# A change to a kernel

A Trainium2 kernel in raw Bass. Each change is traced through the code before it is run; then its result is given, and at the end why.

## The inputs

From the reference program:

~~~python
kernel_name = 'mk_adaln_attn_ffn_d1_seqx_r2_f6b2fd'
~~~

The reference program's inputs, by name, type and shape:

~~~text
x: float32 [8, 512, 512]
itok_B_0_30: int32 [8]
condB_zX: float32 [8]
condB_zY: float32 [8]
condB_zR: float32 [8]
L0_cond_weights: float32 [32, 512, 512]
L0_attn_time_maa_k: float32 [1, 1, 512]
L0_attn_time_maa_v: float32 [1, 1, 512]
L0_attn_time_maa_r: float32 [1, 1, 512]
L0_attn_time_maa_g: float32 [1, 1, 512]
L0_attn_time_decay: float32 [16, 1]
L0_attn_time_faaaa: float32 [16, 1]
L0_attn_Wr: float32 [512, 512]
L0_attn_Wk: float32 [512, 512]
L0_attn_Wv: float32 [512, 512]
L0_attn_Wg: float32 [512, 512]
L0_attn_Wo: float32 [512, 512]
L0_attn_ln_w: float32 [512]
L0_attn_ln_b: float32 [512]
L0_ffn_Wr: float32 [512, 8]
L0_ffn_br: float32 [8]
L0_ffn_W1: float32 [8, 512, 512]
L0_ffn_b1: float32 [8, 512]
L0_ffn_W2: float32 [8, 512, 512]
L0_ffn_b2: float32 [8, 512]
~~~

## The kernel

This version passes the check below. Parts that the changes do not touch are left out, as marked.

~~~python
from contextlib import ExitStack
import numpy as np
import concourse.bass as bass
from concourse import mybir
F32 = mybir.dt.float32
F32R = mybir.dt.float32r
I32 = mybir.dt.int32
ACT = mybir.ActivationFunctionType
ALU = mybir.AluOpType
AX = mybir.AxisListType
P = 128
B, T, D = 8, 512, 512
KT = D // P
H, N = 16, 32
G = P // N
E = 8
CAP = B * T // E
EW = D + 4
META_GATE, META_TOKEN = D, D + 1
TRASH_ROWS = 2 * CAP
# ... lines 21 to 27 stand in the diff
C_EOFF = C_PRI + E
C_TOK = C_EOFF + E
C_TRASH = C_TOK + KT
CW = C_TRASH + 2 * KT
def shape_constants():
# ... lines 33 to 36 left out
    parts = [p == q, p < q, p // N == q // N, np.maximum(q - p - 1, 0), q > p, q + 0 * p,
             P - 1 - p, one * (E - np.arange(E)), one * (CAP * np.arange(E)), B * T + KT * p + r,
             B * T + KT * p + r + 1, B * T + CAP + KT * p + r + 1]
# ... lines 40 to 42 left out
class Step:
    def __init__(self, reg, off):
        self.reg, self.off = reg, off
    def __sub__(self, k):
        return Step(self.reg, self.off - k)
    def __add__(self, k):
        return Step(self.reg, self.off + k)
    def at(self, per, k):
        return self.reg * per + (self.off * per + k)
    def exists(self):
        return not isinstance(self.reg, int) or 0 <= self.reg + self.off < B
    def index(self):
        return self.reg + self.off
def wait(eng, sem, value):
    if isinstance(value, int) and value <= 0:
        return
    eng.wait_ge(sem, value)
def build(nc, x, subj, zxyr, wcond, maa, wproj, wo, decay_heads, decay_rows, bonus, ln_wb, router_w,
# ... lines 61 to 63 left out
    with ctx:
        def sb(name, shape, dt=F32):
            return ctx.enter_context(nc.sbuf_tensor(name, shape, dt))
        def sb_a(name, shape, dt=F32):
            return attention_memory.enter_context(nc.sbuf_tensor(name, shape, dt))
        def sb_e(name, shape, dt=F32):
            return experts_memory.enter_context(nc.sbuf_tensor(name, shape, dt))
        def sem(name):
            return ctx.enter_context(nc.semaphore(name))
# ... lines 73 to 78 left out
        maa_sb = sb("maa_sb", [P, 4, KT])
# ... lines 80 to 85 left out
        zq = sb("zq", [P, 2, B])
        rw_sb = sb("rw_sb", [P, KT, E])
        rb_sb = sb("rb_sb", [P, E])
        subj_sb = sb("subj_sb", [1, B], I32)
# ... lines 90 to 93 left out
        trash = sb("trash", [P, KT])
        slot_i = sb("slot_i", [P, KT], I32)
        b1_sb = sb("b1_sb", [P, E, KT])
# ... lines 97 to 126 stand in the diff
        rows_sb = sb_e("rows_sb", [P, 2, KT * EW])
        w_hi = sb_e("w_hi", [P, 2, 2, KT, D], F32R)
        w_lo = sb_e("w_lo", [P, 2, 2, KT, D], F32R)
        xt_hi = sb_e("xt_hi", [P, KT, CAP], F32R)
        xt_lo = sb_e("xt_lo", [P, KT, CAP], F32R)
        ht = sb_e("ht", [P, KT, CAP])
        ht_hi = sb_e("ht_hi", [P, KT, CAP], F32R)
        ht_lo = sb_e("ht_lo", [P, KT, CAP], F32R)
        res = sb_e("res", [P, 2, KT, D])
        b2_sb = sb_e("b2_sb", [P, 2, D])
        experts_memory.close()
        bank = [ctx.enter_context(nc.psum_tensor(f"bank{i}", [P, 512], F32)) for i in range(8)]
        LOW, HIGH = bank[:4], bank[4:]
# ... lines 140 to 145 left out
        s_xw = sem("s_xw")
        s_wp = [sem(f"s_wp{i}") for i in range(5)]
# ... lines 148 to 154 left out
        s_cond = sem("s_cond")
# ... lines 156 to 159 left out
        s_log = sem("s_log")
        s_pre = sem("s_pre")
        s_sc = sem("s_sc")
        s_ktr = sem("s_ktr")
        s_kv = sem("s_kv")
# ... lines 165 to 170 stand in the diff
        s_sq = sem("s_sq")
        s_sd = sem("s_sd")
        s_aff = sem("s_aff")
# ... lines 174 to 180 stand in the diff
        s_nrm = sem("s_nrm")
        s_wv = sem("s_wv")
        s_x1 = sem("s_x1")
# ... lines 184 to 188 left out
        s_rbd = sem("s_rbd")
# ... lines 190 to 208 left out
        block = ctx.enter_context(nc.Block())
        N_ZERO = 16 * (E + 2)
        N_TAB = 2 + 2 * H + 3
        n_cst, n_cst2 = 6 * 16, 5 * 16
        def used_wait(eng, b, p, tt):
            if tt < KT - 1:
# ... lines 215 to 220 stand in the diff
            with eng.Fori(0, B - 3) as i:
                body(Step(i, 2))
            for b in range(B - 1, B + 2):
                body(Step(0, b))
        def load_weights(sp, t, e):
            n = t.index() * 2 + e
            sp.dma_start(w_raw[:, e, 0, :, :],
                         w1[bass.ds(n, 1)].rearrange("a (k p) f -> p (a k) f", p=P)).then_inc(s_we[e], 16)
            sp.dma_start(w_raw[:, e, 1, :, :],
                         w2[bass.ds(n, 1)].rearrange("a (k p) f -> p (a k) f", p=P)).then_inc(s_we[e], 16)
        def load_rows(sp, t, e):
            n = t.index() * 2 + e
            sp.dma_start(rows_sb[:, e, :],
                         slots[bass.ds(n * CAP, CAP)].rearrange("(p r) c -> p (r c)", r=KT)).then_inc(s_ein[e], 16)
            sp.dma_start(b2_sb[:, e, :], b2[bass.ds(n, 1)].to_broadcast([P, D])).then_inc(s_ein[e], 16)
        @block.sync
        def _(sp):
# ... lines 238 to 241 left out
            sp.dma_start(bonus_sb[:], bonus.to_broadcast([P, H])).then_inc(s_cst, 16)
            sp.dma_start(maa_sb[:], maa).then_inc(s_cst, 16)
            sp.dma_start(zs[:], zxyr.to_broadcast([P, 3, B])).then_inc(s_cst, 16)
# ... lines 245 to 254 stand in the diff
            sp.dma_start(rb_sb[:], router_b.to_broadcast([P, E])).then_inc(s_cst2, 16)
            sp.dma_start(b1_sb[:], b1).then_inc(s_cst2, 16)
# ... lines 257 to 265 stand in the diff
                    wait(sp, s_lv, (b - 2).at(4, 4))
                    wait(sp, s_lq, (b - 2).at(4, 4))
                    wait(sp, s_store, (b - 2).at(16, 16))
                    sp.dma_start(x1h[:, 1:KT + 1, :],
                                 x[bass.ds((b - 1).index(), 1)].rearrange("a (p r) t -> (a p) r t", r=KT)
                                 ).then_inc(s_resid, 16)
                    sp.wait_ge(s_x1, (b - 1).at(4, 4))
                    sp.dma_start(out[bass.ds((b - 1).index() * T, T)].rearrange("(p r) t -> p r t", r=KT),
                                 x1h[:, 1:KT + 1, :]).then_inc(s_store, 16)
                    for lo, hi in ((1, 113), (113, P)):
                        sp.dma_start(x1h[lo:hi, 0, :], x1h[lo - 1:hi - 1, KT, :]).then_inc(s_halo, 16)
                    for lo, hi in ((0, 112), (112, P - 1)):
# ... lines 278 to 291 stand in the diff
                        load_weights(sp, Step(0, 0), e)
                body(Step(0, b))
            sp.wait_ge(s_scat, 64 * B + N_ZERO)
            for e in range(2):
                load_rows(sp, Step(0, 0), e)
            with sp.Fori(0, E // 2 - 1) as i:
                for e in range(2):
                    sp.wait_ge(s_wlo, Step(i, 0).at(4, 2 * e + 2))
                    load_weights(sp, Step(i, 1), e)
                for e in range(2):
                    sp.wait_ge(s_etr, Step(i, 0).at(8, 4 * e + 4))
                    sp.wait_ge(s_tok, Step(i, 0).at(8, 4 * e + 4))
                    sp.wait_ge(s_b2, Step(i, 0).at(8, 4 * e + 4))
                    load_rows(sp, Step(i, 1), e)
# ... lines 306 to 334 stand in the diff
                        ins.then_inc(s_used, 1)
            def output_product(b):
                pe.wait_ge(s_wp[4], 16)
                pe.wait_ge(s_z, b.at(4, 4))
                for r in range(KT):
                    nxt = b + 1
                    if nxt.exists():
                        pe.wait_ge(s_pev, nxt.at(16, 4 * PR_ + r + 1))
                    else:
# ... lines 344 to 350 stand in the diff
                for k in range(KT):
                    if (b + 2).exists():
                        wait(pe, s_pev, (b + 2).at(16, 4 * PG_ + k + 1))
# ... lines 354 to 359 left out
                    for r in range(KT):
                        last = pe.transpose(HIGH[k][:, r * P:(r + 1) * P], du[:, r, k * P:(k + 1) * P], ident)
                    last.then_inc(s_dtr, 1)
# ... lines 363 to 367 left out
                for k in range(KT):
                    pe.wait_ge(s_dev, b.at(4, k + 1))
                    for r in range(KT):
                        last = pe.matmul(LOW[0][:, r * E:(r + 1) * E], dut[:, k % 2, r * P:(r + 1) * P],
# ... lines 372 to 374 left out
            def prefix(b):
# ... lines 376 to 378 left out
                pe.matmul(LOW[1][:, 0:E], tri, cnt[:], start=True, stop=False, skip_group_check=True)
                pe.matmul(LOW[1][:, E:2 * E], ones[:], cnt[:], start=False, stop=True,
                          skip_group_check=True).then_inc(s_pre, 1)
            def scores(b, c):
                for g in range(KT):
# ... lines 384 to 386 left out
                        pe.wait_ge(s_dev, (b - 2).at(4, g + 1))
                    else:
                        pe.wait_ge(s_pev, b.at(16, 4 * PG_ + g + 1))
# ... lines 390 to 396 stand in the diff
                    wait(pe, s_st, b.at(5, (1, 2)[c - 1]))
                elif (b - 1).exists():
                    pe.wait_ge(s_x1, (b - 1).at(4, 3))
                else:
                    pe.wait_ge(s_pev, b.at(16, 4 * PR_ + 3))
            def k_transpose(b, c):
                bank_of_state(b, c)
                for g in range(KT):
                    last = pe.transpose(LOW[2][:, g * P:(g + 1) * P], kr[:, 0, g, c * P:(c + 1) * P], ident)
                last.then_inc(s_ktr, 1)
            def state_product(b, c):
                pe.wait_ge(s_kdec, b.at(3, c + 1))
                for g in range(KT):
                    last = pe.matmul(LOW[2][:, g * P:(g + 1) * P], kdec[:, g * P:(g + 1) * P],
# ... lines 411 to 421 left out
            def from_state(b, c):
# ... lines 423 to 425 left out
                for g in range(KT):
                    last = pe.matmul(LOW[c % 2][:, g * P:(g + 1) * P], state[:, c % 2, g, :], rdec[:, c % 2, g, :],
                                     start=g == 0, stop=False, skip_group_check=True)
                last.then_inc(s_inter, 1)
            def from_scores(b, c):
                if c == 0:
                    bank_of_y(b, 0)
                for g in range(KT):
                    pe.wait_ge(s_mask, b.at(16, 4 * c + g + 1))
                    for i in range(G):
                        h0 = g * P + i * N
                        last = pe.matmul(LOW[c % 2][i * N:(i + 1) * N, g * P:(g + 1) * P], v_sb[:, c, h0:h0 + N],
# ... lines 438 to 443 left out
            def cond_bank(b, m):
                if m > 0:
                    pe.wait_ge(s_hev, (b + 1).at(4, m))
                elif (b - 1).exists():
                    pe.wait_ge(s_x1, (b - 1).at(4, 4))
                else:
                    pe.wait_ge(s_pev, b.at(16, 4 * PR_ + 4))
            def body(b):
# ... lines 452 to 471 left out
                if b.exists():
                    project(b, PK_, LOW, free_k)
                    project(b, PR_, LOW, free_r)
                if (b - 1).exists():
                    output_product(b - 1)
                if b.exists():
                    project(b, PG_, HIGH, free_g)
                if (b - 2).exists():
                    logits(b - 2)
                if not b.exists():
                    if (b - 2).exists():
# ... lines 483 to 488 stand in the diff
                    if c > 0:
# ... lines 490 to 496 stand in the diff
                        variance(b, c - 1)
                    if c < KT - 1:
# ... lines 499 to 502 left out
            for m in range(KT):
                if m == 0:
                    pe.wait_ge(s_cst, n_cst)
# ... lines 506 to 515 stand in the diff
                for k in range(KT):
                    if not first:
                        pe.wait_ge(s_relu, t.at(16, 8 * (e - 1) + 2 * k + 2))
                    for r in range(KT):
                        last = pe.transpose(LOW[k][:, r * P:(r + 1) * P], rows[:, r, k * P:(k + 1) * P], ident)
                    last.then_inc(s_etr, 1)
            def e_up(t, e):
                pe.wait_ge(s_wlo, t.at(4, 2 * e + 1))
                pe.wait_ge(s_xlo, t.at(8, 4 * e + 4))
                for k in range(KT):
                    for m in range(KT):
                        ins = split_product(LOW[m][:], w_hi[:, e, 0, k, m * P:(m + 1) * P],
# ... lines 528 to 531 left out
            def e_down(t, e, part, first):
                if part == 0:
                    pe.wait_ge(s_wlo, t.at(4, 2 * e + 2))
                for m in (2 * part, 2 * part + 1):
                    pe.wait_ge(s_hlo, t.at(8, 4 * e + m + 1))
                    for r in range(KT):
                        if m == 0 and not first:
                            pe.wait_ge(s_b2, t.at(8, 4 * (e - 1) + r + 1))
                        ins = split_product(HIGH[r][:], ht_hi[:, m, r * P:(r + 1) * P],
# ... lines 541 to 562 left out
        def _(act):
# ... lines 564 to 571 left out
            for g in range(KT):
                act.activation(rpow[:, g, :], cst[:, C_Q:C_Q + P], ACT.Exp,
                               scale=rate_p[:, 1, g:g + 1]).then_inc(s_exp, 1)
            act.activation(wpow[:], rate_p[:, 1, :], ACT.Exp, scale=float(P)).then_inc(s_exp, 1)
            def h_evac(b, m, src):
                if m == 0:
                    wait(act, s_mix, (b - 1).at(16, 16))
                act.wait_ge(s_cond, b.at(4, m + 1))
                act.activation(hs[:, m, 1:T + 1], src[:], ACT.Copy).then_inc(s_hev, 1)
            def w_high(t, e, w):
# ... lines 582 to 590 stand in the diff
                    if m == 0:
                        if p == PV_:
# ... lines 593 to 598 stand in the diff
                        act.activation(zt[:, m, :].rearrange("p (r q) -> p r q", r=KT),
                                       banks[m][:].rearrange("p (q r) -> p r q", r=KT), ACT.Gelu).then_inc(s_pev, 1)
                    else:
                        o = v_sb[:, m, :] if p == PV_ else kr[:, p - PK_, m, :]
                        act.activation(o, banks[m][:], ACT.Copy).then_inc(s_pev, 1)
# ... lines 604 to 609 stand in the diff
                act.wait_ge(s_tab, N_TAB)
                act.activation(lq[:, r % 2, :], x1h[:, r + 1, :], ACT.Identity, bias=zq[:, 1, bass.ds(b.index(), 1)],
                               scale=zq[:, 0, bass.ds(b.index(), 1)]).then_inc(s_lq, 1)
            def du_evac(b):
                for k in range(KT):
                    act.wait_ge(s_dtr, b.at(4, k + 1))
                    if k >= 2:
# ... lines 617 to 654 stand in the diff
                    act.wait_ge(s_z, b.at(4, c - 1))
                else:
                    wait(act, s_z, b.at(4, c - 2 + 1))
                act.activation(yc[:, c % 2, :], LOW[c % 2][:], ACT.Copy).then_inc(s_sq, 1)
                wait(act, s_nrm, b.at(8, 2 * c))
                act.activation(sq[:], LOW[c % 2][:], ACT.Square).then_inc(s_sq, 1)
            def deviation(b, c):
                act.wait_ge(s_var, b.at(4, c + 1))
                act.activation(sq[:], LOW[c % 2][:], ACT.Sqrt, bias=eps[:]).then_inc(s_sd, 1)
                act.wait_ge(s_nrm, b.at(8, 2 * c + 2))
                for g in range(KT):
                    y = yc[:, c % 2, g * P:(g + 1) * P]
                    act.activation(y, y, ACT.Identity, bias=lnwb[:, 1, g:g + 1], scale=lnwb[:, 0, g:g + 1]).then_inc(s_aff, 1)
            attention_bodies(act, body)
            def e_evac(t, e):
                for k in range(KT):
                    act.wait_ge(s_etr, t.at(8, 4 * e + k + 1))
                    act.activation(xt_hi[:, k, :], LOW[k][:], ACT.Copy).then_inc(s_xhi, 1)
# ... lines 673 to 701 left out
        def _(dve):
# ... lines 703 to 711 left out
            dve.tensor_scalar(rate_h[:, 1, :], rate_h[:, 0, :], HUGE_RATE, -1.0, ALU.min, ALU.mult).then_inc(s_tab, 1)
            dve.tensor_scalar(rate_p[:, 1, :], rate_p[:, 0, :], HUGE_RATE, -1.0, ALU.min, ALU.mult).then_inc(s_tab, 1)
            for h in range(H):
                d = decay[:, h // G, h % G, :]
                dve.wait_ge(s_exp, 2 + h + 1)
                dve.tensor_tensor(d, d, cst[:, C_GT:C_GT + P], ALU.mult).then_inc(s_tab, 1)
            for h in range(H):
                d = decay[:, h // G, h % G, :]
                dve.wait_ge(s_tab, 2 + h + 1)
                dve.scalar_tensor_tensor(d, ident, bonus_sb[:, h:h + 1], d, ALU.mult, ALU.add).then_inc(s_tab, 1)
            n_tab = N_TAB - 3
            dve.tensor_scalar(zq[:, 0, :], zs[:, 2, :], -1.0, None, ALU.mult).then_inc(s_tab, 1)
# ... lines 724 to 744 stand in the diff
                dve.tensor_tensor(lqr, lqr, y, ALU.mult).then_inc(s_lap, 1)
                dve.wait_ge(s_lap, b.at(20, 5 * r + 3))
                dve.scalar_tensor_tensor(lqr, lhr, zs[:, 0, bass.ds(s, 1)], lqr, ALU.mult, ALU.add).then_inc(s_lap, 1)
                dve.wait_ge(s_lap, b.at(20, 5 * r + 4))
                dve.wait_ge(s_lv, b.at(4, r + 1))
                dve.scalar_tensor_tensor(du[:, r, 0:D], lvr, zs[:, 1, bass.ds(s, 1)], lqr, ALU.mult,
                                         ALU.add).then_inc(s_lap, 1)
            def residual(b):
                dve.wait_ge(s_resid, b.at(16, 16))
                for r in range(KT):
                    dve.wait_ge(s_o, b.at(4, r + 1))
                    dve.tensor_tensor(x1h[:, r + 1, :], LOW[r][:], x1h[:, r + 1, :], ALU.add).then_inc(s_x1, 1)
# ... lines 757 to 760 left out
            def router(b, part):
# ... lines 762 to 769 left out
                mx, cm, se, gate, pn, en, keep, slot = (rs[:, i, :] for i in range(8))
# ... lines 771 to 815 left out
                a = step(dve.tensor_tensor(slot, slot, keep, ALU.mult))
                after(a)
                dve.wait_ge(s_scat, b.at(64, N_ZERO))
                a = step(dve.tensor_tensor(slot_i[:], slot, trash[:], ALU.add))
                assert a == 24
                step(dve.tensor_scalar(du[:, :, META_TOKEN], trash[:], 1.0 - B * T, None, ALU.add))
                after(25)
                step(dve.tensor_scalar(trash[:], trash[:], float(T), None, ALU.add))
                step(dve.tensor_copy(du[:, :, META_GATE], gate))
                for r in range(KT):
                    step(dve.tensor_scalar(du[:, r, 0:D], du[:, r, 0:D], gate[:, r:r + 1], None, ALU.mult))
# ... lines 827 to 839 stand in the diff
                    dve.wait_ge(s_pv, b.at(16, 4 * (c - 1) + i + 1))
                else:
                    wait(dve, s_pv, b.at(16, i - 3))
                dve.tensor_tensor(att[:, i, :], HIGH[i][:], decay[:, i, :, :].rearrange("p h q -> p (h q)"),
                                  ALU.mult).then_inc(s_mask, 1)
            def k_decay(b, c):
                dve.wait_ge(s_ktr, b.at(3, c + 1))
                wait(dve, s_kv, b.at(3, c))
                dve.tensor_tensor(kdec[:].rearrange("p (h n) -> p h n", n=N), LOW[2][:].rearrange("p (h n) -> p h n", n=N),
                                  kpow[:].unsqueeze(2).to_broadcast([P, H, N]), ALU.mult).then_inc(s_kdec, 1)
            def state_step(b, c):
# ... lines 851 to 857 left out
                if c:
                    dve.wait_ge(s_st, b.at(5, 2 * c))
                    dve.wait_ge(s_wst, b.at(2, c))
                    dst = state[:, (c + 1) % 2, :, :].rearrange("p g q -> p (g q)")
                    dve.tensor_tensor(dst, st_new[:], st_old[:], ALU.add).then_inc(s_st, 1)
            def w_low(t, e, w):
                dve.wait_ge(s_whi, t.at(4, 2 * e + w + 1))
                dve.tensor_tensor(w_lo[:, e, w, :, :], w_raw[:, e, w, :, :], w_hi[:, e, w, :, :].bitcast(F32),
                                  ALU.subtract).then_inc(s_wlo, 1)
            def divide(b, c):
                dve.wait_ge(s_sd, b.at(4, c + 1))
                dve.reciprocal(sq[:], sq[:]).then_inc(s_nrm, 1)
# ... lines 870 to 925 stand in the diff
                dve.wait_ge(s_ein[e], t.at(32, 32))
                wait(dve, s_add[e], t.at(64, 0))
                dve.tensor_scalar(tok_f[:, e, :], rows[:, :, META_TOKEN], 0.0, None, ALU.is_equal).then_inc(s_tok, 1)
                dve.wait_ge(s_tok, t.at(8, 4 * e + 1))
                dve.tensor_tensor(tok_f[:, e, :], tok_f[:, e, :],
                                  cst[:, C_TRASH + e * KT:C_TRASH + (e + 1) * KT], ALU.mult).then_inc(s_tok, 1)
                dve.tensor_copy(gate_e[:, e, :], rows[:, :, META_GATE]).then_inc(s_tok, 1)
                dve.wait_ge(s_tok, t.at(8, 4 * e + 3))
                dve.scalar_tensor_tensor(tok_i[:, e, :], tok_f[:, e, :], -1.0, rows[:, :, META_TOKEN], ALU.add,
                                         ALU.add).then_inc(s_tok, 1)
# ... lines 936 to 968 left out
            with dve.Fori(0, E // 2 - 2) as i:
                pair(Step(i, 1), False)
            pair(Step(0, E // 2 - 1), True)
        @block.gpsimd
        def _(pool):
# ... lines 974 to 976 left out
            for e in range(2):
                at = B * T + e * CAP
                pool.dma_start(out[at:at + CAP].rearrange("(p r) c -> p r c", r=KT), du[:, :, 0:D]).then_inc(s_scat, 16)
            pool.wait_ge(s_cst2, n_cst2)
# ... lines 981 to 991 stand in the diff
                    wait(pool, s_inter, b.at(3, 0))
                pool.tensor_tensor(rdec[:, c % 2, :, :], kr[:, 1, :, c * P:(c + 1) * P], rpow[:], ALU.mult).then_inc(s_rdec, 1)
            def state_decay(b, c):
                pool.wait_ge(s_st, b.at(5, 2 * c - 1))
                pool.tensor_tensor(st_old[:].rearrange("p (g q) -> p g q", g=KT), state[:, c % 2, :, :],
                                   wpow[:].unsqueeze(2).to_broadcast([P, KT, P]), ALU.mult).then_inc(s_wst, 1)
            def z_product(b, c):
                pool.wait_ge(s_aff, b.at(16, 4 * c + 4))
                pool.wait_ge(s_pev, b.at(16, 16))
                q = P // KT
                z = zt[:].rearrange("p g (r q) -> p g r q", r=KT)[:, :, :, c * q:(c + 1) * q]
                pool.tensor_tensor(z, yc[:, c % 2, :].rearrange("p (g q r) -> p g r q", g=KT, r=KT), z,
                                   ALU.mult).then_inc(s_z, 1)
            def scatter(b):
                pool.wait_ge(s_rt, b.at(NR, NR))
                pool.sem_inc(s_pool_on, 1)
                pool.wait_ge(s_scat, N_ZERO)
                for r in range(KT):
                    pool.indirect_dma_start(slots, bass.IndirectOffsetOnAxis(slot_i[:, r:r + 1], 0),
                                            du[:, r, :], None).then_inc(s_scat, 16)
            def body(b):
                if (b - 2).exists():
                    for r in range(KT):
                        vertical(b - 2, r)
                if b.exists():
                    r_decay(b, 1)
                    r_decay(b, 2)
                if (b - 2).exists():
                    scatter(b - 2)
                if b.exists():
                    state_decay(b, 1)
                    z_product(b, 0)
                    r_decay(b, 3)
                    state_decay(b, 2)
                    for c in range(1, KT):
                        z_product(b, c)
            attention_bodies(pool, body)
            def add_rows(t, e):
                pool.wait_ge(s_tok, t.at(8, 4 * e + 4))
                for r in range(KT):
                    pool.wait_ge(s_gate, t.at(8, 4 * e + r + 1))
                    pool.sem_inc(s_pool_on, 1)
                    pool.wait_ge(s_store, 16 * B)
                    pool.indirect_dma_start(out, bass.IndirectOffsetOnAxis(tok_i[:, e, r:r + 1], 0),
                                            res[:, e, r, :], None, compute_op=ALU.add).then_inc(s_add[e], 16)
            with pool.Fori(0, E // 2) as i:
                for e in range(2):
                    add_rows(Step(i, 0), e)
# ... lines 1040 to 1079 left out
~~~

## The check

Each version is built for the chip and then run in the instruction-level simulator with its race detector on. The run must end, and the outputs must be finite and agree with the reference within bounds. A version can fail by a data race, a semaphore race, a deadlock, NaN or inf, wrong values, a read of memory that it has not written, or a refusal by the build. The simulator fills memory that was never written with NaN and refuses most reads of bytes that still belong to an earlier tile. The race detector takes semaphore waits and drains, with what follows from them, as order. Queue order serves between TensorE's matmuls and transposes, except in the row-tile case below; on another engine it does not order a compute instruction's write after an earlier compute instruction's read, whatever the distance. It also counts as data races, when nothing orders them, two engines on one PSUM bank and 32-partition quadrant, reads included; two matmuls from different row tiles of one tiling mode into one bank and quadrant; and two Pool instructions in which different Q7 cores both read or both write the same 16 partitions, the cores being counted from each operand's start partition. A wait on an engine's compute instruction covers its earlier compute instructions. Most reads of SBUF or PSUM bytes last written under another tensor's name are refused, padding included.

## Change 1, to the kernel above

~~~diff
--- before.py
+++ after.py
@@ -21,7 +21,7 @@
 GN_EPS = 1e-5 * 64
 HUGE_RATE = 1e30
 PV_, PK_, PR_, PG_ = range(4)
-RING = 8
+RING = 4
 C_ID, C_TRI, C_BLK, C_LAG, C_GT, C_Q = (128 * i for i in range(6))
 C_TAIL = 6 * 128
 C_PRI = C_TAIL + 1
@@ -97,30 +97,35 @@
         tok_f = sb("tok_f", [P, 2, KT])
         tok_i = sb("tok_i", [P, 2, KT], I32)
         gate_e = sb("gate_e", [P, 2, KT])
-        wts = sb_a("wts", [P, 5, KT, D])
-        xw = sb_a("xw", [P, 2, KT * EW])
+        p_hi = sb_a("p_hi", [P, 4, KT, D], F32R)
+        p_lo = sb_a("p_lo", [P, 4, KT, D], F32R)
+        wo_sb = sb_a("wo_sb", [P, KT, D])
+        with ExitStack() as overlaid:
+            xw = overlaid.enter_context(nc.sbuf_tensor("xw", [P, 2, KT, T], F32))
+        mix_hi = sb_a("mix_hi", [P, RING, T], F32R)
+        mix_lo = sb_a("mix_lo", [P, RING, T], F32R)
         hs = sb_a("hs", [P, KT, T + 1])
-        mix = sb_a("mix", [P, RING, T])
         kr = sb_a("kr", [P, 2, KT, T])
         v_sb = sb_a("v_sb", [P, KT, D])
+        att = sb_a("att", [P, KT, G * P])
         decay = sb_a("decay", [P, KT, G, P])
-        att = sb_a("att", [P, KT, G * P])
-        rbd = sb_a("rbd", [P, 2, KT, G, P])
+        rbd = sb_a("rbd", [P, KT, G, P])
         rdec = sb_a("rdec", [P, 2, KT, P])
         kdec = sb_a("kdec", [P, D])
         state = sb_a("state", [P, 2, KT, P])
         st_new = kdec
         st_old = sb_a("st_old", [P, D])
+        mixed = (kdec, st_old)
         zt = sb_a("zt", [P, KT, T])
         yc = sb_a("yc", [P, 2, D])
         sq = sb_a("sq", [P, D])
         x1h = sb_a("x1h", [P, KT + 2, D])
         du = sb_a("du", [P, KT, EW])
-        lh = sb_a("lh", [P, 2, D])
-        lv = sb_a("lv", [P, 2, D])
-        lq = sb_a("lq", [P, 2, D])
+        rpow = sb_a("rpow", [P, KT, P])
+        lv, lq = att[:, 0:2, :], att[:, 2:4, :]
+        lh = rdec[:].rearrange("p c g q -> p c (g q)")
         dut = lh
-        rpow = sb_a("rpow", [P, KT, P])
+        p_raw = (att[:], zt[:], x1h[:, 0:KT, :], kr[:, 1, :, :])
         attention_memory.close()
         w_raw = sb_e("w_raw", [P, 2, 2, KT, D])
         sb_e("o_weights", [P, KT, D])
@@ -165,6 +170,8 @@
         s_inter = sem("s_inter")
         s_pv = sem("s_pv")
         s_var = sem("s_var")
+        s_phi = sem("s_phi")
+        s_mhi = sem("s_mhi")
         s_pev = sem("s_pev")
         s_hev = sem("s_hev")
         s_dev = sem("s_dev")
@@ -174,7 +181,9 @@
         s_lq = sem("s_lq")
         s_rex = sem("s_rex")
         s_diff = sem("s_diff")
+        s_mixed = sem("s_mixed")
         s_mix = sem("s_mix")
+        s_plo = sem("s_plo")
         s_mask = sem("s_mask")
         s_kdec = sem("s_kdec")
         s_st = sem("s_st")
@@ -215,6 +224,9 @@
                 wait(eng, s_used, b.at(12, 3 * p + tt + 1))
             else:
                 wait(eng, s_proj, b.at(16, 4 * p + 4))
+        def after_attention(eng, b):
+            if b.exists():
+                eng.wait_ge(s_pv, b.at(16, 16))
         def attention_bodies(eng, body):
             for b in range(2):
                 body(Step(0, b))
@@ -245,10 +257,13 @@
             sp.wait_ge(s_subj, 16)
             def load_xw(b):
                 s = sp.value_load(subj_sb[0:1, bass.ds(b.index(), 1)], min_val=0, max_val=wcond.shape[0] - 1)
-                sp.dma_start(xw[:, 0, 0:KT * T],
-                             x[bass.ds(b.index(), 1)].rearrange("a (p r) t -> (a p) (r t)", r=KT)).then_inc(s_xw, 16)
-                sp.dma_start(xw[:, 1, 0:KT * T],
-                             wcond[bass.ds(s, 1)].rearrange("a (p r) t -> (a p) (r t)", r=KT)).then_inc(s_xw, 16)
+                xs = x[bass.ds(b.index(), 1)].rearrange("a (p r) t -> (a p) r t", r=KT)
+                ws = wcond[bass.ds(s, 1)].rearrange("a (p r) t -> (a p) r t", r=KT)
+                for r in range(KT):
+                    if (b - 1).exists():
+                        used_wait(sp, b - 1, PG_, r)
+                    sp.dma_start(xw[:, 0, r, :], xs[:, r, :]).then_inc(s_xw, 16)
+                    sp.dma_start(xw[:, 1, r, :], ws[:, r, :]).then_inc(s_xw, 16)
             load_xw(Step(0, 0))
             sp.dma_start(lnwb[:], ln_wb).then_inc(s_cst2, 16)
             sp.dma_start(rw_sb[:], router_w.rearrange("(k p) e -> p k e", p=P)).then_inc(s_cst2, 16)
@@ -257,9 +272,9 @@
             sp.dma_start(trash[:], consts[:, C_TOK:C_TOK + KT]).then_inc(s_cst2, 16)
             for p in range(5):
                 src = wproj[p] if p < 4 else wo
-                sp.dma_start(wts[:, p, :, :], src.rearrange("(k p) o -> p k o", p=P)).then_inc(s_wp[p], 16)
-            sp.wait_ge(s_cond, 4)
-            load_xw(Step(0, 1))
+                dst = p_raw[p] if p < 4 else wo_sb[:]
+                sp.dma_start(dst, src.rearrange("(k p) o -> p k o", p=P)).then_inc(s_wp[p], 16)
+            sp.wait_ge(s_plo, PR_ + 1)
             def body(b):
                 if (b - 1).exists():
                     wait(sp, s_lap, (b - 2).at(20, 20))
@@ -278,14 +293,13 @@
                         sp.dma_start(x1h[lo:hi, KT + 1, :], x1h[lo + 1:hi + 1, 1, :]).then_inc(s_halo, 16)
                     sp.dma_start(x1h[0:1, 0, :], x1h[0:1, 2, :]).then_inc(s_halo, 16)
                     sp.dma_start(x1h[P - 1:P, KT + 1, :], x1h[P - 1:P, KT - 1, :]).then_inc(s_halo, 16)
-                if (b + 2).exists():
-                    sp.wait_ge(s_cond, (b + 1).at(4, 4))
-                    load_xw(b + 2)
+                if b.exists() and (b + 1).exists():
+                    load_xw(b + 1)
             for b in range(2):
                 body(Step(0, b))
-            with sp.Fori(0, B - 4) as i:
+            with sp.Fori(0, B - 3) as i:
                 body(Step(i, 2))
-            for b in range(B - 2, B + 2):
+            for b in range(B - 1, B + 2):
                 if b == B:
                     sp.wait_ge(s_proj, 16 * B)
                     for e in range(2):
@@ -306,29 +320,30 @@
             sp.wait_ge(s_store, 16 * B)
         @block.tensor
         def _(pe):
+            def split_product(dst, lhs_hi, lhs_lo, rhs_hi, rhs_lo, start, stop):
+                pe.matmul(dst, lhs_hi, rhs_hi, start=start, stop=False)
+                pe.matmul(dst, lhs_hi, rhs_lo, start=False, stop=False)
+                return pe.matmul(dst, lhs_lo, rhs_hi, start=False, stop=stop)
             def cond_tile(b, m, dst):
-                xv = xw[:, 0, 0:KT * T].rearrange("p (r t) -> p r t", r=KT)
-                wv = xw[:, 1, 0:KT * T].rearrange("p (r t) -> p r t", r=KT)
                 if m == 0:
-                    pe.wait_ge(s_xw, b.at(32, 32))
+                    pe.wait_ge(s_xw, b.at(128, 128))
                 for r in range(KT):
-                    last = pe.matmul(dst[:], xv[:, r, m * P:(m + 1) * P], wv[:, r, :], start=r == 0, stop=r == KT - 1)
+                    last = pe.matmul(dst[:], xw[:, 0, r, m * P:(m + 1) * P], xw[:, 1, r, :], start=r == 0, stop=r == KT - 1)
                 last.then_inc(s_cond, 1)
             def project(b, p, banks, free):
-                wait(pe, s_wp[p], 16)
-                if p == PV_:
-                    pe.wait_ge(s_wv, 3)
+                pe.wait_ge(s_plo, p + 1)
                 for tt in range(KT):
                     pe.wait_ge(s_mix, b.at(16, 4 * p + tt + 1))
-                    mx = mix[:, (4 * p + tt) % RING, :]
+                    j = (4 * p + tt) % RING
                     for m in range(KT):
                         if tt == 0:
                             free(m)
+                        ms = slice(m * P, (m + 1) * P)
                         if p == PV_:
-                            lhs, rhs = mx[:, m * P:(m + 1) * P], wts[:, p, tt, :]
+                            operands = (mix_hi[:, j, ms], mix_lo[:, j, ms], p_hi[:, p, tt, :], p_lo[:, p, tt, :])
                         else:
-                            lhs, rhs = wts[:, p, tt, m * P:(m + 1) * P], mx
-                        ins = pe.matmul(banks[m][:], lhs, rhs, start=tt == 0, stop=tt == KT - 1)
+                            operands = (p_hi[:, p, tt, ms], p_lo[:, p, tt, ms], mix_hi[:, j, :], mix_lo[:, j, :])
+                        ins = split_product(banks[m][:], *operands, tt == 0, tt == KT - 1)
                         if tt == KT - 1:
                             ins.then_inc(s_proj, 1)
                     if tt < KT - 1:
@@ -344,7 +359,7 @@
                         wait(pe, s_sd, b.at(4, 4))
                         wait(pe, s_st, b.at(5, 5))
                     for k in range(KT):
-                        last = pe.matmul(LOW[r][:], zt[:, k, r * P:(r + 1) * P], wts[:, 4, k, :],
+                        last = pe.matmul(LOW[r][:], zt[:, k, r * P:(r + 1) * P], wo_sb[:, k, :],
                                          start=k == 0, stop=k == KT - 1)
                     last.then_inc(s_o, 1)
             def logits(b):
@@ -390,7 +405,7 @@
                     if g == 0:
                         pe.wait_ge(s_rbd, b.at(16, 4 * c + 4))
                     pe.matmul(HIGH[g][:], kr[:, 0, g, c * P:(c + 1) * P],
-                              rbd[:, c % 2, g, :, :].rearrange("p i q -> p (i q)"), start=True,
+                              rbd[:, g, :, :].rearrange("p i q -> p (i q)"), start=True,
                               stop=True).then_inc(s_sc, 1)
             def bank_of_state(b, c):
                 if c > 0:
@@ -483,6 +498,9 @@
                         prefix(b - 2)
                     return
                 for c in range(KT):
+                    if c == KT - 1 and (b + 1).exists():
+                        cond_bank(b, c)
+                        cond_tile(b + 1, c, LOW[3])
                     scores(b, c)
                     if c < KT - 1:
                         k_transpose(b, c)
@@ -490,7 +508,7 @@
                         from_scores(b, c - 1)
                     elif (b - 2).exists():
                         prefix(b - 2)
-                    if (b + 1).exists():
+                    if c < KT - 1 and (b + 1).exists():
                         cond_bank(b, c)
                         cond_tile(b + 1, c, LOW[3])
                     if c > 0:
@@ -506,10 +524,6 @@
                     pe.wait_ge(s_init, 2)
                 cond_tile(Step(0, 0), m, LOW[m])
             attention_bodies(pe, body)
-            def split_product(dst, lhs_hi, lhs_lo, rhs_hi, rhs_lo, start, stop):
-                pe.matmul(dst, lhs_hi, rhs_hi, start=start, stop=False)
-                pe.matmul(dst, lhs_hi, rhs_lo, start=False, stop=False)
-                return pe.matmul(dst, lhs_lo, rhs_hi, start=False, stop=stop)
             def e_transpose(t, e, first):
                 pe.wait_ge(s_ein[e], t.at(32, 32))
                 rows = rows_sb[:, e, :].rearrange("p (r c) -> p r c", r=KT)
@@ -582,9 +596,27 @@
                 if w == 0:
                     act.wait_ge(s_we[e], t.at(32, 32))
                 act.activation(w_hi[:, e, w, :, :], w_raw[:, e, w, :, :], ACT.Copy).then_inc(s_whi, 1)
+            def mix_high(b, t):
+                j = t - RING
+                if t == 0:
+                    act.wait_ge(s_cond, b.at(4, 4))
+                used_wait(act, b if j >= 0 else b - 1, (j % 16) // 4, j % 4)
+                act.wait_ge(s_mixed, b.at(16, t + 1))
+                act.activation(mix_hi[:, t % RING, :], mixed[t % 2][:], ACT.Copy).then_inc(s_mhi, 1)
+            def p_high(p):
+                if p == PV_:
+                    act.wait_ge(s_wv, 3)
+                else:
+                    act.wait_ge(s_wp[p], 16)
+                act.activation(p_hi[:, p, :, :], p_raw[p], ACT.Copy).then_inc(s_phi, 1)
+            p_high(PV_)
             act.wait_ge(s_init, 2)
             for m in range(KT):
                 h_evac(Step(0, 0), m, LOW[m])
+            for t in range(KT):
+                mix_high(Step(0, 0), t)
+            for p in (PK_, PR_, PG_):
+                p_high(p)
             def proj_evac(b, p, banks):
                 for m in range(KT):
                     act.wait_ge(s_proj, b.at(16, 4 * p + m + 1))
@@ -593,6 +625,7 @@
                             wait(act, s_pv, b.at(16, 0))
                         if p == PR_:
                             wait(act, s_rbd, b.at(16, 0))
+                            act.wait_ge(s_plo, PG_ + 1)
                         if p == PG_:
                             wait(act, s_o, b.at(4, 0))
                     if p == PG_:
@@ -604,6 +637,7 @@
             def lap_factor(b, r):
                 if r == 0:
                     act.wait_ge(s_x1, b.at(4, 4))
+                    after_attention(act, b + 1)
                 if r >= 2:
                     act.wait_ge(s_lap, b.at(20, 5 * (r - 2) + 5))
                 act.sem_inc(s_act_on, 1)
@@ -617,38 +651,60 @@
                         act.wait_ge(s_log, b.at(4, k - 1))
                     act.activation(dut[:, k % 2, :], HIGH[k][:], ACT.Copy).then_inc(s_dev, 1)
             def body(b):
-                if b.exists():
+                now, before, last = b.exists(), (b - 1).exists(), (b - 2).exists()
+                if last:
+                    lap_factor(b - 2, 0)
+                    lap_factor(b - 2, 1)
+                if now:
+                    mix_high(b, 4)
+                    mix_high(b, 5)
                     proj_evac(b, PV_, HIGH)
-                if (b - 1).exists():
+                if before:
                     deviation(b - 1, KT - 1)
-                if not b.exists() and (b - 1).exists():
+                if not now and before:
                     act.wait_ge(s_pv, 16 * B)
                     for e in range(2):
                         for w in range(2):
                             w_high(Step(0, 0), e, w)
-                if (b - 2).exists():
-                    lap_factor(b - 2, 0)
-                    lap_factor(b - 2, 1)
-                if b.exists():
+                if now:
+                    mix_high(b, 6)
+                    mix_high(b, 7)
+                if last:
+                    lap_factor(b - 2, 2)
+                if now:
+                    mix_high(b, 8)
                     proj_evac(b, PK_, LOW)
-                if (b - 2).exists():
-                    lap_factor(b - 2, 2)
+                    mix_high(b, 9)
+                if last:
                     lap_factor(b - 2, 3)
-                if b.exists():
+                if now:
+                    mix_high(b, 10)
+                    mix_high(b, 11)
                     proj_evac(b, PR_, LOW)
+                    for t in range(12, 16):
+                        mix_high(b, t)
                     proj_evac(b, PG_, HIGH)
                 if (b - 2).exists():
                     du_evac(b - 2)
                     act.wait_ge(s_rt, (b - 2).at(NR, 3))
                     act.activation(lg[:, 2, :, :], lg[:, 1, :, :], ACT.Exp).then_inc(s_rex, 1)
                 if b.exists():
-                    for c in range(KT + 1):
+                    for c in range(KT):
+                        if c == KT - 1 and (b + 1).exists():
+                            h_evac(b + 1, c, LOW[3])
+                            mix_high(b + 1, 0)
                         if c > 0:
                             squares(b, c - 1)
-                        if c < KT and (b + 1).exists():
+                        if c < KT - 1 and (b + 1).exists():
                             h_evac(b + 1, c, LOW[3])
-                        if 0 < c < KT:
+                        if c == KT - 1 and (b + 1).exists():
+                            mix_high(b + 1, 1)
+                        if c > 0:
                             deviation(b, c - 1)
+                    if (b + 1).exists():
+                        mix_high(b + 1, 2)
+                        mix_high(b + 1, 3)
+                    squares(b, KT - 1)
             def squares(b, c):
                 act.wait_ge(s_pv, b.at(16, 4 * c + 4))
                 if c >= 2:
@@ -724,21 +780,29 @@
             dve.tensor_tensor(zq[:, 1, :], zs[:, 0, :], zs[:, 1, :], ALU.add).then_inc(s_tab, 1)
             dve.wait_ge(s_tab, n_tab + 2)
             dve.scalar_tensor_tensor(zq[:, 1, :], zq[:, 1, :], -2.0, zs[:, 2, :], ALU.mult, ALU.add).then_inc(s_tab, 1)
-            def mixing(b, p):
-                for tt in range(KT):
-                    j = 4 * p + tt - RING
-                    m = mix[:, (4 * p + tt) % RING, :]
-                    if p == PV_:
-                        dve.wait_ge(s_hev, b.at(4, tt + 1))
-                    used_wait(dve, b if j >= 0 else b - 1, (j % 16) // 4, j % 4)
-                    dve.tensor_tensor(m, hs[:, tt, 0:T], hs[:, tt, 1:T + 1], ALU.subtract).then_inc(s_diff, 1)
-                    dve.wait_ge(s_diff, b.at(16, 4 * p + tt + 1))
-                    dve.scalar_tensor_tensor(m, m, maa_sb[:, p, tt:tt + 1], hs[:, tt, 1:T + 1],
-                                             ALU.mult, ALU.add).then_inc(s_mix, 1)
+            def mixed_tile(b, t):
+                p, tt = t // 4, t % 4
+                m = mixed[t % 2][:]
+                if p == PV_:
+                    dve.wait_ge(s_hev, b.at(4, tt + 1))
+                dve.tensor_tensor(m, hs[:, tt, 0:T], hs[:, tt, 1:T + 1], ALU.subtract).then_inc(s_diff, 1)
+                dve.wait_ge(s_diff, b.at(16, t + 1))
+                dve.scalar_tensor_tensor(m, m, maa_sb[:, p, tt:tt + 1], hs[:, tt, 1:T + 1],
+                                         ALU.mult, ALU.add).then_inc(s_mixed, 1)
+            def mixed_low(b, t):
+                dve.wait_ge(s_mhi, b.at(16, t + 1))
+                dve.tensor_tensor(mix_lo[:, t % RING, :], mixed[t % 2][:], mix_hi[:, t % RING, :].bitcast(F32),
+                                  ALU.subtract).then_inc(s_mix, 1)
+            def p_low(p):
+                dve.wait_ge(s_phi, p + 1)
+                dve.tensor_tensor(p_lo[:, p, :, :], p_raw[p], p_hi[:, p, :, :].bitcast(F32),
+                                  ALU.subtract).then_inc(s_plo, 1)
             def laplacian(b, r):
                 y = x1h[:, r + 1, :]
                 s = b.index()
                 lhr, lvr, lqr = lh[:, r % 2, :], lv[:, r % 2, :], lq[:, r % 2, :]
+                if r == 0:
+                    after_attention(dve, b + 1)
                 dve.tensor_tensor(lhr[:, 1:D - 1], y[:, 0:D - 2], y[:, 2:D], ALU.add).then_inc(s_lap, 1)
                 dve.tensor_scalar(lhr[:, 0:D:D - 1], y[:, 1:D - 1:D - 3], 2.0, None, ALU.mult).then_inc(s_lap, 1)
                 dve.wait_ge(s_lq, b.at(4, r + 1))
@@ -827,13 +891,10 @@
                 assert n[0] == NR
             def r_spread(b, c):
                 dve.wait_ge(s_pev, b.at(16, 12))
-                if c >= 2:
-                    dve.wait_ge(s_sc, b.at(16, 4 * (c - 2) + 4))
-                else:
-                    wait(dve, s_sc, b.at(16, 4 * (c - 2) + 4))
+                wait(dve, s_sc, b.at(16, 4 * c))
                 for i in range(G):
                     hp = slice(i * N, (i + 1) * N)
-                    dve.tensor_copy(rbd[hp, c % 2, :, i, :], kr[hp, 1, :, c * P:(c + 1) * P]).then_inc(s_rbd, 1)
+                    dve.tensor_copy(rbd[hp, :, i, :], kr[hp, 1, :, c * P:(c + 1) * P]).then_inc(s_rbd, 1)
             def mask(b, c, i):
                 dve.wait_ge(s_sc, b.at(16, 4 * c + i + 1))
                 if c > 0:
@@ -870,56 +931,70 @@
                 dve.wait_ge(s_nrm, b.at(8, 2 * c + 1))
                 dve.tensor_tensor(yc[:, c % 2, :], yc[:, c % 2, :], sq[:], ALU.mult).then_inc(s_nrm, 1)
             def body(b):
-                if (b - 2).exists():
+                now, before, last = b.exists(), (b - 1).exists(), (b - 2).exists()
+                if last:
                     dve.wait_ge(s_halo, (b - 2).at(96, 96))
                     dve.wait_ge(s_scat, (b - 2).at(64, N_ZERO))
-                for p in (PK_, PR_, PG_):
-                    if b.exists():
-                        mixing(b, p)
-                    if p == PK_ and (b - 1).exists():
+                for t in range(4, 16):
+                    if now:
+                        mixed_tile(b, t)
+                    if last and t in (4, 5, 9, 11):
+                        laplacian(b - 2, (4, 5, 9, 11).index(t))
+                    if t == 7 and before:
                         divide(b - 1, KT - 1)
-                    if (b - 2).exists():
-                        laplacian(b - 2, p - 1)
-                if (b - 2).exists():
-                    laplacian(b - 2, 3)
-                if b.exists():
+                    if now:
+                        mixed_low(b, t)
+                if now:
                     r_spread(b, 0)
-                    r_spread(b, 1)
-                if (b - 1).exists():
+                if before:
                     residual(b - 1)
-                if (b - 2).exists():
+                if last:
                     router(b - 2, 0)
-                if not b.exists() and (b - 1).exists():
+                if not now and before:
                     for e in range(2):
                         for w in range(2):
                             w_low(Step(0, 0), e, w)
-                if not b.exists():
+                if not now:
                     router(b - 2, 1)
                     return
                 for c in range(KT):
+                    v_mix = c == KT - 1 and (b + 1).exists()
+                    if v_mix:
+                        mixed_tile(b + 1, 0)
                     for i in range(G):
                         mask(b, c, i)
                         if i == 0 and c < KT - 1:
                             k_decay(b, c)
-                    if c < 2:
-                        r_spread(b, c + 2)
+                        if i == 1 and v_mix:
+                            mixed_low(b + 1, 0)
                     if c < KT - 1:
+                        r_spread(b, c + 1)
                         state_step(b, c)
+                    if v_mix:
+                        mixed_tile(b + 1, 1)
                     if c > 0:
                         divide(b, c - 1)
-                    if c == 0 and (b - 2).exists():
+                    if c == 0 and last:
                         router(b - 2, 1)
-                if (b + 1).exists():
-                    mixing(b + 1, PV_)
+                    if v_mix:
+                        mixed_low(b + 1, 1)
+                        for t in (2, 3):
+                            mixed_tile(b + 1, t)
+                            mixed_low(b + 1, t)
             dve.wait_ge(s_cst2, n_cst2)
-            wv = wts[:, PV_, :, :].rearrange("p k (h n) -> p k h n", n=N)
+            wv = p_raw[PV_].rearrange("p k (h n) -> p k h n", n=N)
             dve.wait_ge(s_wp[PV_], 16)
             dve.tensor_reduce(vmean[:], wv, AX.X, ALU.add).then_inc(s_wv, 1)
             dve.wait_ge(s_wv, 1)
             dve.tensor_scalar(vmean[:], vmean[:], 1.0 / N, None, ALU.mult).then_inc(s_wv, 1)
             dve.wait_ge(s_wv, 2)
             dve.tensor_tensor(wv, wv, vmean[:].unsqueeze(3).to_broadcast([P, KT, H, N]), ALU.subtract).then_inc(s_wv, 1)
-            mixing(Step(0, 0), PV_)
+            p_low(PV_)
+            for t in range(KT):
+                mixed_tile(Step(0, 0), t)
+                mixed_low(Step(0, 0), t)
+            for p in (PK_, PR_, PG_):
+                p_low(p)
             attention_bodies(dve, body)
             def tokens(t, e):
                 rows = rows_sb[:, e, :].rearrange("p (r c) -> p r c", r=KT)
@@ -981,11 +1056,15 @@
             pool.wait_ge(s_exp, 2 + H + 1 + KT + 1)
             def vertical(b, r):
                 pool.wait_ge(s_halo, b.at(96, 96))
+                if r == 0:
+                    after_attention(pool, b + 1)
                 if r >= 2:
                     pool.wait_ge(s_lap, b.at(20, 5 * (r - 2) + 5))
                 pool.tensor_tensor(lv[:, r % 2, :], x1h[:, r, :], x1h[:, r + 2, :], ALU.add).then_inc(s_lv, 1)
             def r_decay(b, c):
                 pool.wait_ge(s_pev, b.at(16, 12))
+                if c == 1 and (b - 2).exists():
+                    pool.wait_ge(s_log, (b - 2).at(4, 4))
                 if c >= 3:
                     pool.wait_ge(s_inter, b.at(3, c - 2))
                 else:
~~~

### Trace

1. Hunks in order, no judgement.
- RING 8→4: slot count of the mix ring.
- Buffers: `wts` becomes `p_hi`, `p_lo`, `wo_sb`. `xw` is entered in a stack that closes at once, so `mix_hi`/`mix_lo` take its bytes. `rbd` loses its double buffer. `lv, lq` become views of `att`, `lh` of `rdec`, `mixed` is `(kdec, st_old)`, and `p_raw` views `att`, `zt`, `x1h`, `kr`.
- Semaphores s_phi, s_mhi, s_mixed, s_plo; helper `after_attention`.
- SP: `load_xw` makes 8 DMAs per image with `used_wait`; projection weights go to `p_raw`; the loop bounds move.
- PE: `project` uses `split_product`; `wo_sb` in `output_product`; single `rbd`; at c=3 the condition tile moves ahead of `scores`.
- ACT: `mix_high`, `p_high`, new order in `body`.
- DVE: `mixed_tile`, `mixed_low`, `p_low`, new order, `r_spread(b, c + 1)`.
- Pool: waits in `vertical` and `r_decay`.

2. Space, bytes per partition. New attention tensors: p_hi 32768, p_lo 32768, wo_sb 8192, mix pair 16384 (running 90112), hs 8208 (98320), kr 16384 (114704), v_sb 8192 (122896), att 8192 (131088), decay 8192 (139280), rbd 8192 (147472), rdec 4096 (151568), kdec 2048, state 4096, st_old 2048 (159760), zt 8192, yc 4096, sq 2048 (174096), x1h 12288 (186384), du 8256, rpow 2048: 196688. The old list sums to 200912. The total shrinks, so space is no problem.

3. Does the `xw`/`mix` overlay collide? `xw[:,0,r]` is slot r of `mix_hi`, `xw[:,1,r]` slot r of `mix_lo`. `load_xw(b+1)` waits `used_wait(sp, b, PG_, r)`: tile 12+r, slot r, s_used 12b+9+r+1, or s_proj 16b+16 for r=3. Writes back into the ring come after `act.wait_ge(s_cond, b.at(4, 4))`, and `mixed_low` waits s_mhi. The count is 8×16 = 128, as in `b.at(128, 128)`. Closed.

4. Do the raw weights get overwritten early? `x1h` (PR_) is first loaded after `sp.wait_ge(s_plo, PR_ + 1)`; `kr[:,1]` (PG_) is written in the PR_ evacuation, after `act.wait_ge(s_plo, PG_ + 1)`. `zt` (PK_) is written in the later PG_ evacuation; `att` (PV_) in later masks by DVE, which waited on own products in between. Start-up order: p_high(PV_) needs s_wv 3, p_low(PV_) needs s_phi 1, then tiles 0 to 3 alternate through s_mixed, s_mhi. For these tiles of image 0 the ring waits have values ≤ 0 and are skipped. No cycle appears there.

5. Does `mixed_tile` overwrite `kdec` while DVE still reads it? Tile t and t+2 share a buffer; the diff of t+1 is waited for through s_diff, which covers `mixed_low(t)`. At c=2 `state_step` reads `st_new[:], st_old[:]`; then `divide(b, 1)` waits on its own reciprocal (s_nrm), covering that add before `mixed_tile(b+1, 0)` at c=3. Closed.

6. Single `rbd`: `r_spread(b, c+1)` waits s_sc to 16b+4(c+1), which counts all four scores of chunk c. PE waits s_rbd 4c+4 for the new content. Closed.

7. The expert tensors reuse the attention bytes from the same base. w_raw is 2·2·4·512·4 = 32768: 0–32768. `o_weights` 8192: 32768–40960. rows_sb 2·4·516·4 = 16512: up to 57472. w_hi 32768: 57472–90240. w_lo: 90240–123008.
In the old layout `wts` held `wo` as its fifth plane at 32768–40960, exactly the unused placeholder `sb_e("o_weights", [P, KT, D])`. Now that placeholder lies over `p_lo`, while `wo_sb` is at 65536–73728. Those bytes are inside w_hi: w_hi[:,0,0] is 57472–65664 and w_hi[:,0,1] is 65664–73856. Does anything keep `w_high` behind the last read of `wo_sb`?

8. Follow body(B), B=8. ACT: `deviation(b - 1, KT - 1)` for image 7, then `act.wait_ge(s_pv, 16 * B)`, then `w_high(Step(0, 0), e, w)`, whose wait is s_we at 32. SP issued those loads after `sp.wait_ge(s_proj, 16 * B)` and before its body(8), so s_we carries no s_x1 of image 7. ACT has met only s_x1 of image 6 through `lap_factor(6, ·)`.
PE: `output_product(7)` in its body(8) waits `s_z, b.at(4, 4)`, then reads `wo_sb[:, k, :]`. Pool's last z_product waits `s_aff, b.at(16, 16)`, which ACT raises in the very `deviation` that stands just before `w_high`. So the read comes after s_aff, and the write comes after the same s_aff on ACT. No wait on s_o(7) stands ahead of the write, and no wait on s_whi ahead of the read.

9. Could s_pv or s_we order them indirectly? s_pv 128 counts image 7's last attention products, earlier than `output_product(7)` on PE. s_we follows the projections, earlier still. Neither covers it. So the ACT write of w_hi and the PE read of `wo_sb` share bytes 65536–73728 with nothing between them: a data race on every schedule. The timing is poor as well: z_product on Pool takes microseconds, so ACT may well replace `wo` before PE reads it.

10. A second place: w_lo ends at 123008 while `att` starts at about 122900, so about the last 100 bytes of w_lo are the start of `lv[:, 0, :]`. DVE writes `w_low(0, 1, 1)` in body(8) after `residual(7)`; Pool's `vertical(7, 0)` in body(9) waits s_halo (from s_x1 of 7) and s_pv, neither of which follows w_low. That is another unordered pair, and w_lo's tail can be overwritten by `lv`. In the old layout `lv` lay beyond w_lo.

11. Weighing: the ring overlay, the raw-weight overlay and the start-up chain hold. The wo_sb/w_hi overlap is certain, and it is met in body(8) before the lv overlap. It may also appear as a read of bytes under another name or as wrong numbers, but the unordered access itself is the root. Forecast: a data race, ACT's `w_high` against PE's `output_product(7)`.

Verdict before the run: it fails with a data race (chance of passing: 4 in 100).

### Result

The version deadlocked.

~~~text
DeadlockException: Deadlock detected!
simulate(): machine quiescent with 56 timeline(s) still parked — deadlock:
  core 0 I-143: parked on SemWait { wait: SyncWait { sync_type: semaphore, id: 148, ant_name: Some("s_x1"), wait_mode: sem_ge_imm, wait_value: Some(4), wait_reg: None }, receive_overhead_ns: 0 }
  core 0 I-3525: parked on SemWait { wait: SyncWait { sync_type: semaphore, id: 146, ant_name: Some("s_nrm"), wait_mode: sem_ge_imm, wait_value: Some(8), wait_reg: None }, receive_overhead_ns: 8 }
  core 0 I-4772: parked on SemWait { wait: SyncWait { sync_type: semaphore, id: 130, ant_name: Some("s_mhi"), wait_mode: sem_ge_imm, wait_value: Some(23), wait_reg: None }, receive_overhead_ns: 7 }
[cut]
~~~

## Trying a fix

The message parks s_x1 at 4, s_nrm at 8 and s_mhi at 23; the rest is cut. In body(1), ACT's `deviation(b - 1, KT - 1)` waits s_nrm 8, raised by DVE's `divide(b - 1, KT - 1)` at t = 7. DVE stands earlier, in `mixed_low(b, 6)`, waiting 16 + 7 = 23. ACT calls `mix_high(b, 6)` only after that deviation: a cycle. `if t == 7 and before:` closes it; s_x1 4 is downstream, since `residual(0)` follows. `divide` must precede `mixed_low(b, 6)`, after `mixed_tile(b, 6)`; this keeps ACT's order. Steps 7 to 10 also give overlaps that the stop hid, so `wo_sb` goes under `o_weights` and `decay` under w_lo's tail. Likewise b2_sb, at 180352–184448, covers x1h rows of image 7's store, whose s_store SP never awaits; x1h moves below it, zt above.

~~~diff
--- before.py
+++ after.py
@@ -99,6 +99,6 @@
         gate_e = sb("gate_e", [P, 2, KT])
         p_hi = sb_a("p_hi", [P, 4, KT, D], F32R)
+        wo_sb = sb_a("wo_sb", [P, KT, D])
         p_lo = sb_a("p_lo", [P, 4, KT, D], F32R)
-        wo_sb = sb_a("wo_sb", [P, KT, D])
         with ExitStack() as overlaid:
             xw = overlaid.enter_context(nc.sbuf_tensor("xw", [P, 2, KT, T], F32))
@@ -108,6 +108,6 @@
         kr = sb_a("kr", [P, 2, KT, T])
         v_sb = sb_a("v_sb", [P, KT, D])
+        decay = sb_a("decay", [P, KT, G, P])
         att = sb_a("att", [P, KT, G * P])
-        decay = sb_a("decay", [P, KT, G, P])
         rbd = sb_a("rbd", [P, KT, G, P])
         rdec = sb_a("rdec", [P, 2, KT, P])
@@ -117,8 +117,8 @@
         st_old = sb_a("st_old", [P, D])
         mixed = (kdec, st_old)
-        zt = sb_a("zt", [P, KT, T])
         yc = sb_a("yc", [P, 2, D])
         sq = sb_a("sq", [P, D])
         x1h = sb_a("x1h", [P, KT + 2, D])
+        zt = sb_a("zt", [P, KT, T])
         du = sb_a("du", [P, KT, EW])
         rpow = sb_a("rpow", [P, KT, P])
@@ -941,5 +941,5 @@
                     if last and t in (4, 5, 9, 11):
                         laplacian(b - 2, (4, 5, 9, 11).index(t))
-                    if t == 7 and before:
+                    if t == 6 and before:
                         divide(b - 1, KT - 1)
                     if now:
~~~

At t = 6 the divide needs only s_sd from ACT, which has by then every mixed tile it asks for; s_nrm 8 then frees `mix_high(b, 6)`. The total stays 196688 bytes. wo_sb lands at 32768–40960, att starts at about 131100 beyond w_lo, and x1h at about 165900–178200 lies inside res, as before the change. The left-out bank waits and the order of res after the last store are the remaining risk; a pass is more likely than not. Chance of passing: 73 in 100.

The patched version deadlocked.

~~~text
DeadlockException: Deadlock detected!
simulate(): machine quiescent with 6 timeline(s) still parked — deadlock:
  Core 0: ACT waits for DVE, DVE waits for PL, PL waits for ACT.
  The program has branches, so an instruction said to be still to come may never run.
  Core 0: ACT is stuck at I-3693 (Activation, kernel.py:605): s_mixed (Sem140) is 37 and must be >= 38. DVE I-4983 (TensorScalarPtr, kernel.py:790) adds 1 on each pass of its loop, and DVE is stuck in that loop at I-6697; 27 more instructions would add to it.
  Core 0: DVE is stuck at I-6697 (FusedRegOps, just before kernel.py:814): s_lv (Sem155) is 0 and must be >= 1. PL I-6344 (TensorTensor, kernel.py:1063) would add 1, but comes 6 instructions after I-6327, where PL is stuck; 15 more instructions would add to it.
[cut]
~~~

### A second try, on top of the first

The first cycle is gone: ACT and DVE now stand in body(2). It hid a second. ACT, in `mix_high(2, 5)`, waits s_mixed 32 + 6 = 38. DVE has done `mixed_tile(2, 4)`, count 37, and waits s_lv 1 in `laplacian(0, 0)`, placed at t = 4. Pool raises it in `vertical(0, 0)`, whose body(2) follows `z_product(1, 3)`; that waits s_aff 32 from ACT's `deviation(1, 3)`, called after `mix_high(b, 5)`. Pool's own wait is cut; this rests on the six-instruction distance. The change's tuple `(4, 5, 9, 11)` set it off, and even with `mix_high` satisfied the deviation needs the later divide. So both slots before `divide` must move behind it. Positions 7 and 8 do that and still precede what `lap_factor(b - 2, 2)` and `lap_factor(b - 2, 3)` block, tiles 8 and 10.

~~~diff
--- before.py
+++ after.py
@@ -939,6 +939,6 @@
                     if now:
                         mixed_tile(b, t)
-                    if last and t in (4, 5, 9, 11):
-                        laplacian(b - 2, (4, 5, 9, 11).index(t))
+                    if last and t in (7, 8, 9, 11):
+                        laplacian(b - 2, (7, 8, 9, 11).index(t))
                     if t == 6 and before:
                         divide(b - 1, KT - 1)
~~~

DVE now feeds ACT tiles 4 to 6 and divides before it asks for s_lv, so ACT finishes the deviation, Pool its z_product and then vertical. `lap_factor(b - 2, 2)` needs the laplacian at t = 7, before tile 8 is asked of ACT; row 3 likewise comes after t = 8. Body(B) keeps the same order. No count or byte changes. What is left is a race that two deadlocks hid, or a left-out PE bank wait; a pass stays likelier than not. Chance of passing: 77 in 100.

The patched version passed the check.

The pass confirms that both waiting cycles are gone. No run kept the layout of change 1 with the cycles gone, so the overlaps that the moves address were never seen to fail; no version was run on a chip. The patch cures; `laplacian` rows 0 and 1 give up slots 4 and 5.

"must precede" and "must move behind it" are too strong: by the printed waits, moving ACT's `deviation` behind `mix_high(b, 6)` could open the first cycle, and moving Pool's `vertical` ahead of the last `z_product` the second. "SP never awaits" is false: SP ends on `sp.wait_ge(s_store, 16 * B)`, after `load_rows`.

## Why change 1 failed

The rule comes from the code's waits: an in-order queue must not wait for work that its peer issues only behind a wait on that queue's own later work. The second cycle is the same rule over three engines. Before the change, `mixing` waited on ACT only for the tiles of `PV_` (s_hev), not for those that `body` places around `divide`, and `divide` came ahead of the first `laplacian`. The Trainium skill lists unsatisfiable waits as a cause of hangs, so a chip would hang too.

The trace in hindsight. Step 4 tested for a cycle only at start-up, and step 8 took ACT's `deviation(b - 1, KT - 1)` as reached without asking where its `divide` is issued. No step put ACT's new `body` beside DVE's, or Pool's beside both.

Step 9's "on every schedule" is false: the run stops in image 1, while that race sits after image 7. Step 11's forecast falls with it. The byte overlaps of steps 7 and 10 follow from the printed sizes, taking one base for both sets of tensors as step 7 does, but no run reached them.

Step 10 is wrong that its pair is unordered. `vertical(7, 0)` has no s_pv wait, because `after_attention(pool, b + 1)` is skipped for image 8. Earlier on Pool's queue, `scatter(6)` in body(8) runs `pool.wait_ge(s_rt, b.at(NR, NR))`, and DVE issues `router(6, 1)`, which completes that count, after `w_low`. So the write of `lv` is ordered after `w_low`: that overlap would spoil the tail of `w_lo` rather than race with its write.

The patched version passed with the race detector on and both overlaps moved away. No run kept the old layout with the cycles gone, so neither overlap was seen to fail.

To carry over. When a change makes two in-order queues alternate per tile, write the issue orders side by side for each early image until the pattern is steady, with every third queue that feeds them. Check that each wait between the tiles is fed by work that stands, through any chain of queues, behind no wait on the waiting queue's own later work.
